# A change to a kernel

A Trainium2 kernel in raw Bass. Each change is traced through the code before it is run; then its result is given, and at the end why.

## The inputs

From the reference program:

~~~python
kernel_name = 'mk_metaformer_d4_conv_nchw256_r4_b13ede'
~~~

The reference program's inputs, by name, type and shape:

~~~text
x: float32 [4, 64, 16, 16]
L0_conv_fc_w: float32 [64, 64]
L0_conv_fc_b: float32 [64]
L0_conv_dist_w: float32 [16, 64]
L0_conv_bn_gamma: float32 [64]
L0_conv_bn_beta: float32 [64]
L0_ffn_router_w: float32 [8, 64]
L0_ffn_w1: float32 [8, 682, 64]
L0_ffn_w2: float32 [8, 64, 682]
L0_ffn_w3: float32 [8, 682, 64]
L1_conv_Wq: float32 [64, 64]
L1_conv_Wk: float32 [16, 64]
L1_conv_Wv: float32 [16, 64]
L1_conv_gamma_q: float32 [64]
L1_conv_beta_q: float32 [64]
L1_conv_gamma_v: float32 [16]
L1_conv_beta_v: float32 [16]
L1_conv_pos_w: float32 [16, 1, 7, 7]
L1_conv_pos_b: float32 [16]
L1_ffn_Wr: float32 [64, 8]
L1_ffn_br: float32 [8]
L1_ffn_W1: float32 [8, 64, 128]
L1_ffn_b1: float32 [8, 128]
L1_ffn_W2: float32 [8, 128, 64]
L1_ffn_b2: float32 [8, 64]
L1_ffn_gamma: float32 [64]
L1_ffn_beta: float32 [64]
L2_conv_w_qkv: float32 [384, 64, 3, 3]
L2_conv_head_scale: float32 [8]
L2_conv_w_out: float32 [64, 128, 1, 1]
L2_conv_gamma: float32 [64]
L2_conv_beta: float32 [64]
L2_ffn_gate_w: float32 [64, 8]
L2_ffn_gate_b: float32 [8]
L2_ffn_w1: float32 [8, 64, 256]
L2_ffn_b1: float32 [8, 256]
L2_ffn_w2: float32 [8, 256, 64]
L2_ffn_b2: float32 [8, 64]
L3_conv_w_l: float32 [32, 64, 3, 3]
L3_conv_s_l: float32 [32]
L3_conv_o_l: float32 [32]
L3_conv_w_r: float32 [32, 64, 3, 3]
L3_conv_s_r: float32 [32]
L3_conv_o_r: float32 [32]
L3_conv_w_t: float32 [32, 64, 3, 3]
L3_conv_s_t: float32 [32]
L3_conv_o_t: float32 [32]
L3_conv_w_b: float32 [32, 64, 3, 3]
L3_conv_s_b: float32 [32]
L3_conv_o_b: float32 [32]
L3_conv_w2: float32 [64, 32, 3, 3]
L3_conv_s2: float32 [64]
L3_conv_o2: float32 [64]
L3_conv_w1: float32 [64, 64, 1, 1]
L3_conv_s1: float32 [64]
L3_conv_o1: float32 [64]
L3_ffn_W_gat: float32 [64, 16]
L3_ffn_att_src: float32 [4, 4]
L3_ffn_att_dst: float32 [4, 4]
L3_ffn_b_gat: float32 [16]
L3_ffn_ln_gamma: float32 [16]
L3_ffn_ln_beta: float32 [16]
L3_ffn_W1: float32 [4, 64, 128]
L3_ffn_b1: float32 [4, 128]
L3_ffn_W2: float32 [4, 128, 64]
L3_ffn_b2: float32 [4, 64]
L3_ffn_edge_index: int32 [2, 262144]
~~~

## The kernel

This version passes the check below. Parts that the changes do not touch are left out, as marked.

~~~python
from contextlib import ExitStack
import numpy as np
import concourse.bass as bass
from concourse import mybir
F32 = mybir.dt.float32
F32R = mybir.dt.float32r
F16 = mybir.dt.float16
I32 = mybir.dt.int32
ALU = mybir.AluOpType
ACT = mybir.ActivationFunctionType
AX = mybir.AxisListType
P = 128
C = 64
B, HH, WW = 4, 16, 16
N = HH * WW
T = B * N
NB = T // P
HALF = 512
# ... lines 19 to 21 left out
        self.sem, self.n, self.base = sem, 0, 0
# ... lines 23 to 31 left out
class Shared:
    def __init__(self, nc, ctx):
        self.nc, self.ctx, self.sems, self.norms, self.backs, self.pads = nc, ctx, {}, 0, 0, 0
        self.dve_step = Chain(self.sem("dve_step"))
        self.act_step = Chain(self.sem("act_step"))
        sb = lambda name, shape: ctx.enter_context(nc.sbuf_tensor(name, shape, F32))
# ... lines 38 to 41 left out
        self.stat = sb("stat", [P, 4, NB])
        self.XT = sb("XT", [C + 1, T])
        self.Y = sb("Y", [C, T])
        self.Y2 = sb("Y2", [P, HALF])
        self.ident = sb("ident", [P, P])
        self.PS = ctx.enter_context(nc.psum_tensor("PS", [P, 8, HALF], F32))
    def sem(self, name):
        if name not in self.sems:
            self.sems[name] = self.nc.alloc_semaphore(name)
        return self.sems[name]
    def retire(self):
        kept = ("dve_step", "act_step", "norm_", "y_", "padded_zero", "early_", "l3k_")
# ... lines 54 to 56 left out
def over(ap, shape):
    return ap.unsqueeze(2).broadcast_to(shape)
def norm_vector(v, m, eps):
    k = m.norms + 1
    do = lambda ins: m.dve_step(v, ins)
    var, dev, rdev = (m.stat[:, j, :] for j in range(1, 4))
# ... lines 63 to 69 left out
    v.tensor_scalar(var.unsqueeze(2), m.moments[:, :, 7:8], eps, None, ALU.add).then_inc(m.sem("norm_var"), 1)
    do(v.tensor_tensor(m.Xn[:], m.X[:], m.moments[:, :, 6:7].broadcast_to(full), ALU.subtract))
    v.wait_ge(m.sem("norm_dev"), k)
# ... lines 73 to 75 left out
def norm_scalar(a, m):
    k = m.norms + 1
    a.wait_ge(m.sem("norm_var"), k)
    a.activation(m.stat[:, 2, :], m.stat[:, 1, :], ACT.Sqrt).then_inc(m.sem("norm_dev"), 1)
    for h in range(2):
        a.wait_ge(m.sem("norm_turned"), 2 * (k - 1) + h + 1)
        a.copy(m.XT[0:C, h * HALF:(h + 1) * HALF], m.PS[0:C, h, :]).then_inc(m.sem("norm_xt"), 1)
def image_copy(eng, m, padded, b, low):
    src = m.PS[0:C, b // 2, (b % 2) * N:(b % 2 + 1) * N].rearrange("c (h w) -> c h w", h=HH)
    dst = padded[low * C:(low + 1) * C, b, 1 - low:1 - low + HH, 1:1 + WW]
    return eng.copy(dst, src) if b < 2 else eng.tensor_copy(dst, src)
def images_scalar(a, m, padded):
    k = m.norms + 1
    a.wait_ge(m.sem("norm_var"), k)
    a.activation(m.stat[:, 2, :], m.stat[:, 1, :], ACT.Sqrt).then_inc(m.sem("norm_dev"), 1)
    a.wait_ge(m.sem("padded_zero"), m.pads + 1)
    a.wait_ge(m.sem("norm_turned"), 2 * (k - 1) + 1)
    for b in range(2):
        for low in range(2):
            image_copy(a, m, padded, b, low).then_inc(m.sem("norm_first"), 1)
    a.copy(m.XT[0:C, 0:HALF], m.PS[0:C, 0, :]).then_inc(m.sem("norm_xt"), 1)
def images_vector(v, m, padded):
    k = m.norms + 1
    v.wait_ge(m.sem("padded_zero"), m.pads + 1)
    v.wait_ge(m.sem("norm_turned"), 2 * (k - 1) + 2)
    for b in range(2, B):
        for low in range(2):
            image_copy(v, m, padded, b, low).then_inc(m.sem("norm_second"), 1)
    v.tensor_copy(m.XT[0:C, HALF:T], m.PS[0:C, 1, :]).then_inc(m.sem("norm_xt"), 1)
def images_tensor(t, m):
    k = m.norms + 1
    t.wait_ge(m.sem("norm_out"), k)
    for j in range(NB):
        last = t.transpose(m.PS[0:C, j // 4, (j % 4) * P:(j % 4 + 1) * P], m.Xn[:, j, :], m.ident[:])
# ... lines 110 to 116 stand in the diff
        last = t.transpose(m.PS[0:C, j // 4, (j % 4) * P:(j % 4 + 1) * P], m.Xn[:, j, :], m.ident[:])
        if j % 4 == 3:
            last.then_inc(m.sem("norm_turned"), 1)
def norm_tensor(t, m):
    turn_tensor(t, m)
    t.wait_ge(m.sem("norm_xt"), 2 * (m.norms + 1))
def high_scalar(a, m, xs):
    k = m.norms + 1
    a.wait_ge(m.sem("norm_var"), k)
    a.activation(m.stat[:, 2, :], m.stat[:, 1, :], ACT.Sqrt).then_inc(m.sem("norm_dev"), 1)
    for h in range(2):
        a.wait_ge(m.sem("norm_turned"), 2 * (k - 1) + h + 1)
        a.copy(xs[0:C, h * HALF:(h + 1) * HALF], m.PS[0:C, h, :]).then_inc(m.sem("norm_xt"), 1)
def low_vector(v, m, xs, h, sem):
    part = slice(h * HALF, (h + 1) * HALF)
    v.wait_ge(m.sem("norm_xt"), 2 * m.norms + h + 1)
    v.tensor_tensor(xs[C:2 * C, part], m.PS[0:C, h, :], xs[0:C, part], ALU.subtract).then_inc(sem, 1)
def back_tensor(t, m, stacked=False):
    t.wait_ge(m.sem("y_ready"), m.backs + 1)
    if stacked:
        for j in range(NB // 2):
            last = t.transpose(m.PS[:, 7, j * P:(j + 1) * P], m.Y2[:, j * P:(j + 1) * P], m.ident[:])
    else:
        for j in range(NB):
            last = t.transpose(m.PS[:, 7, j * C:(j + 1) * C], m.Y[:, j * P:(j + 1) * P], m.ident[0:C, 0:C])
# ... lines 142 to 151 left out
def batch_stats_vector(v, m, rows, src, stats, agg, eps, gamma, beta, scale, shift, tag):
    do = lambda ins: m.dve_step(v, ins)
    for j, s in enumerate(src):
        do(v.bn_stats(stats[0:rows, j, :], s))
    do(v.bn_aggr(agg[0:rows, 0:2], stats[0:rows, 0:len(src), :]))
# ... lines 157 to 161 left out
    v.tensor_tensor(shift, beta, agg[0:rows, 5:6], ALU.subtract).then_inc(m.sem(tag + "_affine"), 1)
    v.wait_ge(m.sem(tag + "_affine"), 1)
def batch_stats_scalar(a, m, rows, agg, tag):
    a.wait_ge(m.sem(tag + "_var"), 1)
    a.activation(agg[0:rows, 3:4], agg[0:rows, 2:3], ACT.Sqrt).then_inc(m.sem(tag + "_dev"), 1)
def softmax_vector(v, m, p, rows, blocks, mx, tag, k):
# ... lines 168 to 170 left out
    v.tensor_tensor(p, p, over(mx, shape), ALU.subtract).then_inc(m.sem(tag + "_less_max"), 1)
# ... lines 172 to 189 left out
def load_stage(nc, m, w):
    with ExitStack() as ctx:
# ... lines 192 to 195 left out
        def _(sp):
            sp.dma_start(m.ident[:], w["ident"]).then_inc(loaded, 16)
            sp.dma_start(xc[:].rearrange("c (b n) -> c b n", b=B), w["x"]).then_inc(loaded, 16)
            sp.dma_start(m.XT[C:C + 1, :], w["ones"]).then_inc(loaded, 16)
            sp.wait_ge(loaded, 48)
        @block.tensor
        def _(t):
            t.wait_ge(loaded, 48)
            for j in range(NB):
                last = t.transpose(m.PS[:, 0, j * C:(j + 1) * C], xc[:, j * P:(j + 1) * P], m.ident[0:C, 0:C])
# ... lines 206 to 210 left out
EMB, NEAR = 16, 24
FAR2 = float(np.nextafter(np.float32(100.0), np.float32(200.0)))
DIST_ROWS = 64 + EMB
def l0_conv_stage(nc, m, w, ew):
    k = m.norms + 1
    with ExitStack() as ctx:
        sb = lambda name, shape: ctx.enter_context(nc.sbuf_tensor("l0c_" + name, shape, F32))
        dist_w, fc_w, bn = sb("dist_w", [C, EMB]), sb("fc_w", [C + 1, C]), sb("bn", [C, 2])
# ... lines 219 to 228 left out
        S = lambda name: m.sem("l0c_" + name)
# ... lines 230 to 232 left out
        def _(sp):
            sp.dma_start(dist_w[:], w["l0_dist_w"]).then_inc(S("w"), 16)
            sp.dma_start(fc_w[:], w["l0_fc_w"]).then_inc(S("w"), 16)
            sp.dma_start(bn[:], w["l0_bn"]).then_inc(S("w"), 16)
# ... lines 237 to 239 left out
        def _(g):
            ew.ready(g)
            for k, buf in enumerate((left, right)):
# ... lines 243 to 251 left out
        def _(a):
            norm_scalar(a, m)
            for h in range(2):
                half = slice(h * HALF, (h + 1) * HALF)
# ... lines 256 to 258 left out
                a.copy(right[0:EMB, half], m.PS[0:EMB, h, :]).then_inc(S("rows"), 1)
                a.mul(left[0:EMB, half], m.PS[0:EMB, h, :], 2.0).then_inc(S("rows"), 1)
                a.activation(left[32:32 + EMB, half], m.PS[0:EMB, h, :], ACT.Square).then_inc(S("rows"), 1)
                a.activation(right[64:64 + EMB, half], m.PS[0:EMB, h, :], ACT.Square).then_inc(S("rows"), 1)
            a.wait_ge(S("lin"), 1)
            a.copy(lin[:, :, 0:C], m.PS[:, 6, :].rearrange("p (n c) -> p n c", n=NB)).then_inc(S("lin_sb"), 1)
            for b in range(B):
                a.wait_ge(S("inc_turned"), b + 1)
                a.copy(incT[:, 2 * b:2 * b + 2, :], m.PS[:, 2 + b, :].rearrange("p (a n) -> p a n", a=2)).then_inc(S("incT"), 1)
            batch_stats_scalar(a, m, C, agg, "l0c_bn")
            a.activation(agg[:, 7:8], m.ident[0:C, 0:1], ACT.Silu).then_inc(S("table"), 1)
            a.wait_ge(S("rdev"), 1)
            a.activation(aff[:, 0:1], bn[:, 0:1], ACT.Copy, scale=agg[:, 4:5]).then_inc(S("scale"), 1)
# ... lines 272 to 274 left out
            a.activation(aff[:, 1:2], agg[:, 5:6], ACT.Identity, bias=bn[:, 1:2], scale=-1.0).then_inc(S("scale"), 1)
# ... lines 276 to 280 left out
        def _(t):
            norm_tensor(t, m)
            t.wait_ge(S("w"), 48)
            for h in range(2):
                t.matmul(m.PS[0:EMB, h, :], dist_w[:], m.XT[0:C, h * HALF:(h + 1) * HALF], start=True, stop=True).then_inc(S("emb"), 1)
# ... lines 286 to 298 left out
            t.transpose(m.PS[:, 7, 0:P], m.ident[:], m.ident[:]).then_inc(S("eye"), 1)
# ... lines 300 to 337 left out
        def _(v):
# ... lines 339 to 343 left out
            def nearest(b):
# ... lines 345 to 347 left out
                for r in range(NEAR // 8):
                    src = near if r == 0 else work
# ... lines 350 to 404 left out
HP = -(-HID // -(-HID // P))
HT = [(j * HP, min(HP, HID - j * HP)) for j in range(-(-HID // HP))]
RAWS = 2
RING0, HIDS, LAG = 3, 6, 4
class L0Weights:
    def __init__(self, nc, ctx, m):
        sb = lambda name, shape, dt=F32: ctx.enter_context(nc.sbuf_tensor("l0w_" + name, shape, dt))
        self.m = m
        self.hi, self.lo = sb("hi", [2 * C, E0, 2, HID], F32R), sb("lo", [2 * C, E0, 2, HID], F32R)
# ... lines 414 to 417 left out
        sb = lambda name, shape: ctx.enter_context(nc.sbuf_tensor("l0w_" + name, shape, F32))
        self.raw = [sb(f"raw{s}", [2 * C, 2, HID]) for s in range(RAWS)]
        self.w2 = sb("w2", [P, E0, len(HT), C])
    def sem(self, name):
        return self.m.sem("early_" + name)
    def load(self, sp, w):
        S, full, tail = self.sem, HT[:-1], HT[-1]
        sp.wait_ge(S("w2_zero"), 1)
        for e in range(E0):
            if e >= RAWS:
                sp.wait_ge(S("split"), e - RAWS + 1)
            for k, name in enumerate(("l0_w1", "l0_w3")):
                for r in range(2):
                    sp.dma_start(self.raw[e % RAWS][r * C:(r + 1) * C, k, :], w[name][e]).then_inc(S(f"raw{e % RAWS}"), 16)
# ... lines 432 to 440 left out
    def split(self, g):
        S = self.sem
        for e in range(E0):
            raw, hi, lo = self.raw[e % RAWS], self.hi[:, e], self.lo[:, e]
            g.wait_ge(S(f"raw{e % RAWS}"), 64 * (e // RAWS + 1))
            g.tensor_tensor(hi, raw[:], self.zeros[:].unsqueeze(2).broadcast_to([2 * C, 2, HID]), ALU.add).then_inc(S("hi"), 1)
            g.wait_ge(S("hi"), 2 * e + 1)
            g.tensor_tensor(lo, raw[:], hi, ALU.subtract).then_inc(S("split"), 1)
            w2, high, low = self.w2[0:HP, e], self.w2p[0:HP, e, :, 0:C], self.w2p[0:HP, e, :, C:2 * C]
            g.wait_ge(S(f"w2_{e}"), 32)
            g.tensor_tensor(high, w2, self.zeros[0:HP, 0:1].unsqueeze(2).broadcast_to([HP, len(HT), C]), ALU.add).then_inc(S("hi"), 1)
            g.wait_ge(S("hi"), 2 * e + 2)
            g.tensor_tensor(low, w2, high, ALU.subtract).then_inc(S("split2"), 1)
def l0_ffn_stage(nc, m, w, ew):
    with ExitStack() as ctx:
        sb = lambda name, shape, dt=F32: ctx.enter_context(nc.sbuf_tensor("l0f_" + name, shape, dt))
# ... lines 457 to 465 left out
        S = lambda name: m.sem("l0f_" + name)
# ... lines 467 to 483 left out
        def _(g):
            def add(e, h):
                g.wait_ge(S("part"), 2 * e + h + 1)
                if e == 0:
                    g.tensor_tensor(acc[:, h, :], part[:, h, :], ew.zeros[:, 0:1].broadcast_to([P, HALF]), ALU.add).then_inc(S("acc"), 1)
# ... lines 489 to 491 left out
            for q, (e, h, j) in enumerate(steps):
                k = HT[j][1]
                if not by_dve[q]:
# ... lines 495 to 497 left out
                    g.tensor_tensor(hid_lo[0:k, q % HIDS, :], hid[0:k, q % HIDS, :], hid_hi[0:k, q % HIDS, :], ALU.subtract).then_inc(S("low_pool"), 1)
# ... lines 499 to 561 left out
        def _(a):
            norm_scalar(a, m)
            a.wait_ge(m.sem("norm_xt"), 2 * m.norms + 2)
# ... lines 565 to 568 left out
            def high(q):
# ... lines 570 to 595 left out
        def _(v):
# ... lines 597 to 627 left out
            v.tensor_tensor(fold[:], m.ident[:, 0:C], m.ident[:, C:2 * C], ALU.add).then_inc(S("fold"), 1)
            norm_vector(v, m, 1e-5)
            v.wait_ge(S("xs"), 1)
            v.tensor_tensor(xs[C:2 * C, :], m.XT[0:C, :], xs[0:C, :], ALU.subtract).then_inc(S("xs"), 1)
# ... lines 632 to 635 left out
            for r, (kind, at) in enumerate(slots[1:], 1):
# ... lines 637 to 642 left out
                elif kind == "gate":
# ... lines 644 to 651 left out
                    if at == E0 - 1:
                        for h, done in enumerate((S("acc"), m.sem("y_ready"))):
                            v.wait_ge(S("acc"), 2 * (E0 - 1) + h)
                            v.tensor_tensor(acc[:, h, :], acc[:, h, :], part[:, h, :], ALU.add).then_inc(done, 1)
                else:
# ... lines 657 to 662 left out
                    if at and by_dve[at - 1]:
# ... lines 664 to 666 left out
                        v.tensor_tensor(hid_lo[0:kb, b % HIDS, :], hid[0:kb, b % HIDS, :], hid_hi[0:kb, b % HIDS, :], ALU.subtract).then_inc(S("low_dve"), 1)
# ... lines 668 to 674 left out
def l1_conv_stage(nc, m, w):
    with ExitStack() as ctx:
        sb = lambda name, shape, dt=F32: ctx.enter_context(nc.sbuf_tensor("l1c_" + name, shape, dt))
        raw7, raw = sb("raw7", [2 * C, VD]), sb("raw", [2 * C, 7, P])
        hi7, lo7, hi, lo = sb("hi7", [2 * C, VD], F32R), sb("lo7", [2 * C, VD], F32R), sb("hi", [2 * C, 7, P], F32R), sb("lo", [2 * C, 7, P], F32R)
# ... lines 680 to 693 left out
        S = lambda name: m.sem("l1c_" + name)
        rows_of = lambda j: VD if j == 0 else P
        bank = lambda j: 2 + 2 * (j % 3)
# ... lines 697 to 699 left out
        def _(sp):
            for k in range(2):
                half = slice(k * C, (k + 1) * C)
                sp.dma_start(raw7[half], w["l1_wv7"]).then_inc(S("raw7"), 16)
                sp.dma_start(raw[half, 0:2, :], w["l1_wv"]).then_inc(S("raw"), 16)
                sp.dma_start(raw[half, 2:6, :], w["l1_wq"]).then_inc(S("raw"), 16)
                sp.dma_start(raw[half, 6, :], w["l1_wk"]).then_inc(S("raw"), 16)
            for dst, src in ((bn6[:, 0:2, :], "l1_bnv"), (bn6[:, 2:6, :], "l1_bnq"), (bn7[:, 0, :], "l1_bnv7")):
                sp.dma_start(dst, w[src]).then_inc(S("bn"), 16)
            for dst, src in ((pos_w, "l1_pos_w"), (pos_b, "l1_pos_b"), (pick, "l1_pick")):
                sp.dma_start(dst[:], w[src]).then_inc(S("w"), 16)
            sp.wait_ge(S("vimg"), B)
            for r in range(R1):
                sp.dma_start(vrow[r * VD:(r + 1) * VD], vimg[:, :, r:r + HH, :]).then_inc(S("vrow"), 16)
        @block.gpsimd
        def _(g):
# ... lines 716 to 720 left out
            for k, (whole, high, low) in enumerate(((raw7[:], hi7[:], lo7[:]), (raw[:, 0:2, :], hi[:, 0:2, :], lo[:, 0:2, :]))):
                if k == 1:
                    g.wait_ge(S("raw"), 96)
                nothing = zeros[:, 0:1] if k == 0 else zeros[:, 0:1].unsqueeze(2)
                g.tensor_tensor(high, whole, nothing.broadcast_to(whole.shape), ALU.add).then_inc(S("hi"), 1)
                g.wait_ge(S("hi"), k + 1)
                g.tensor_tensor(low, whole, high, ALU.subtract).then_inc(S("split"), 1)
            g.wait_ge(S("high"), 1)
            g.tensor_tensor(lo[:, 2:7, :], raw[:, 2:7, :], hi[:, 2:7, :], ALU.subtract).then_inc(S("split"), 1)
        @block.tensor
        def _(t):
# ... lines 732 to 759 left out
            for j in range(7):
                t.wait_ge(S("split"), 1 if j == 0 else 2 if j < 3 else 3)
                if j == 3:
                    project(0, P, (hi[:, 6, :], lo[:, 6, :])).then_inc(S("key"), 1)
# ... lines 764 to 766 left out
                project(bank(j), rows_of(j), (hi7[:], lo7[:]) if j == 0 else (hi[:, j - 1, :], lo[:, j - 1, :])).then_inc(S("proj"), 1)
# ... lines 768 to 777 left out
        def _(a):
            high_scalar(a, m, xs)
            a.wait_ge(S("raw"), 96)
            a.copy(hi[:, 2:7, :], raw[:, 2:7, :]).then_inc(S("high"), 1)
            def take(j):
                a.wait_ge(S("proj"), j + 1)
                a.copy(proj[:, j - 1, :].rearrange("p (k f) -> p k f", k=2), m.PS[:, bank(j):bank(j) + 2, :]).then_inc(S("taken"), 1)
            def deviations(part, tag):
                a.wait_ge(S(tag + "_var"), 1)
                a.activation(part[:, :, 3:4], part[:, :, 2:3], ACT.Sqrt).then_inc(S(tag + "_dev"), 1)
# ... lines 788 to 823 left out
        def _(v):
# ... lines 825 to 828 left out
            v.wait_ge(S("bn"), 48)
            def statistics(j, agg):
# ... lines 831 to 835 left out
                for h in range(2):
                    src = proj[:, j - 1, h * HALF:(h + 1) * HALF] if j else m.PS[0:rows, bank(0) + h, :]
# ... lines 838 to 840 left out
            def affine(agg, aff, bn, tag):
# ... lines 842 to 847 left out
                v.tensor_tensor(aff[:, :, 1:2], bn[:, :, 1:2], agg[:, :, 5:6], ALU.subtract).then_inc(S(tag + "_affine"), 1)
# ... lines 849 to 884 left out
def l1_ffn_stage(nc, m, w, codes):
    with ExitStack() as ctx:
        sb = lambda name, shape, dt=F32: ctx.enter_context(nc.sbuf_tensor("l1f_" + name, shape, dt))
        wr, br = sb("wr", [C, E1]), sb("br", [B, E1])
        raw, b1 = sb("raw", [2 * C, E1, F1]), sb("b1", [F1, E1])
        hi, lo = sb("hi", [2 * C, E1, F1], F32R), sb("lo", [2 * C, E1, F1], F32R)
# ... lines 891 to 905 left out
        S = lambda name: m.sem("l1f_" + name)
        codes.packing(nc, ctx)
        nw = 8
        bank = lambda j: (2, 3, 1, 7)[j % 4]
# ... lines 910 to 912 left out
        def _(sp):
            for k in range(2):
                sp.dma_start(raw[k * C:(k + 1) * C, :, :], w["l1_w1"]).then_inc(S("raw"), 16)
            for dst, src in ((wr, "l1_wr"), (br, "l1_br"), (b1, "l1_b1"), (w2, "l1_w2"), (b2, "l1_b2"),
                             (lnw, "l1_ln"), (pickb, "pick4"), (ones, "ones4")):
                sp.dma_start(dst[:], w[src]).then_inc(S("w"), 16)
            codes.load(sp, w)
        @block.gpsimd
        def _(g):
# ... lines 922 to 924 left out
            g.wait_ge(S("raw"), 32)
            for k in range(2):
                part = slice(k * E1 // 2, (k + 1) * E1 // 2)
                shape = [2 * C, E1 // 2, F1]
                g.tensor_tensor(hi[:, part, :], raw[:, part, :], zeros[:, 0:1].unsqueeze(2).broadcast_to(shape), ALU.add).then_inc(S("hi"), 1)
                g.wait_ge(S("hi"), k + 1)
                g.tensor_tensor(lo[:, part, :], raw[:, part, :], hi[:, part, :], ALU.subtract).then_inc(S("split"), 1)
        @block.tensor
        def _(t):
            def up(j):
# ... lines 935 to 938 left out
                for part in (hi, lo):
                    last = t.matmul(m.PS[:, bank(j), :], part[:, e, :], xs[:, h * HALF:(h + 1) * HALF], start=(part is hi), stop=(part is lo))
# ... lines 941 to 953 left out
            t.transpose(m.PS[0:E1, 4, 0:B], rt[:, 0, 0:E1], m.ident[0:B, 0:B])
# ... lines 955 to 964 left out
            for j, (h, e) in enumerate(steps):
# ... lines 966 to 972 left out
        def _(a):
            def gelu(j):
                h, e = steps[j]
                a.wait_ge(S("up"), j + 1)
                a.activation(hid[:, j, :], m.PS[:, bank(j), :], ACT.Gelu, bias=b1[:, e:e + 1]).then_inc(S("hid"), 1)
            norm_scalar(a, m)
            a.wait_ge(m.sem("norm_xt"), 2 * m.norms + 2)
            a.copy(xs[0:C, :], m.XT[0:C, :]).then_inc(S("xs"), 1)
# ... lines 981 to 985 left out
            a.copy(gateT[:], m.PS[0:E1, 4, 0:B]).then_inc(S("gateT"), 1)
            a.wait_ge(S("b2g"), 1)
            m.act_step(a, a.copy(b2g[:], m.PS[:, 6, 0:B // 2]))
# ... lines 989 to 995 left out
            a.activation(m.stat[:, 2, :], m.stat[:, 1, :], ACT.Sqrt).then_inc(S("dev"), 1)
        @block.vector
        def _(v):
# ... lines 999 to 1001 left out
            v.wait_ge(m.sem("norm_xt"), 2 * m.norms + 2)
            do(v.tensor_reduce(mean[:], m.XT[0:C, :].rearrange("c (b n) -> c b n", b=B), AX.X, ALU.add))
            v.tensor_scalar(mean[:], mean[:], 1.0 / N, None, ALU.mult).then_inc(S("mean"), 1)
            v.wait_ge(S("xs"), 1)
            v.tensor_tensor(xs[C:2 * C, :], m.XT[0:C, :], xs[0:C, :], ALU.subtract).then_inc(S("xs"), 1)
# ... lines 1007 to 1021 left out
            v.tensor_tensor(rt[:, 0, 0:E1], rt[:, 0, 0:E1], mx[:].broadcast_to([B, E1]), ALU.subtract).then_inc(S("less_top"), 1)
# ... lines 1023 to 1034 left out
            mean8, var8, dev8, rdev8 = (m.stat[:, j, :] for j in range(4))
            full = [P, NB, C]
            turned, view = turned_result(m, True)
            do(v.tensor_tensor(view(R), view(m.Xn), turned, ALU.add))
            do(v.tensor_reduce(mean8, R[:], AX.X, ALU.add))
            do(v.tensor_scalar(mean8, mean8, 1.0 / C, None, ALU.mult))
            do(v.tensor_tensor(R[:], R[:], over(mean8, full), ALU.subtract))
# ... lines 1042 to 1047 left out
            do(v.tensor_tensor(R[:], R[:], lnw[:, 0:1, :].broadcast_to(full), ALU.mult))
            do(v.tensor_tensor(R[:], R[:], lnw[:, 1:2, :].broadcast_to(full), ALU.add))
            do(v.tensor_tensor(m.X[:], m.X[:], R[:], ALU.add))
    m.norms += 1
    m.backs += 1
HEADS2, D2 = 8, 16
INNER2 = HEADS2 * D2
PADH, PADW = HH + 2, WW + 2
TAPS = [(dy, dx) for dy in range(3) for dx in range(3)]
PAIRS = [(dy, dx) for dy in (0, 2) for dx in range(3)]
QUAD = 32
# ... lines 1059 to 1065 stand in the diff
        far = sb("far", [P, HEADS2, 2 * N])
# ... lines 1067 to 1074 stand in the diff
        root, root_hi, root_b = sb("root", [P, 2, T]), sb("root_hi", [P, 2, T], F32R), sb("root_b", [P, 2, T])
# ... lines 1076 to 1081 stand in the diff
        S = lambda name: m.sem("l2c_" + name)
        nw = 6 + 16
        quads = [(p, b) for p in range(2) for b in range(B)]
        n = 2 * len(quads)
        head_of = lambda r, p: 2 * r + p
# ... lines 1087 to 1097 stand in the diff
            for p in range(2):
                for r in range(4):
                    g = head_of(r, p)
                    rows = slice(QUAD * r, QUAD * (r + 1))
                    sp.dma_start(same[:, p, rows], w["head"][:, g, 0:QUAD]).then_inc(S("w"), 16)
# ... lines 1103 to 1123 stand in the diff
                t.wait_ge(S("squares"), x + 1)
                if c >= 2:
                    t.wait_ge(S("root"), c - 1)
                if c == 1:
                    t.wait_ge(S("rz"), 1)
                for h in range(2):
# ... lines 1130 to 1139 stand in the diff
                r, p = g // 2, g % 2
                for j in range(2):
                    last = t.matmul(m.PS[QUAD * r:QUAD * (r + 1), 5, p * N:(p + 1) * N], ones[:], pb[:, g, j * N:(j + 1) * N],
                                    start=(j == 0), stop=(j == 1), tile_position=(0, QUAD * r))
# ... lines 1144 to 1156 stand in the diff
            def sums(u):
                p, b = quads[u // 2]
                t.wait_ge(S("norms"), 3 + p)
                if u:
                    t.wait_ge(S("log"), u)
                else:
                    t.wait_ge(S("root"), 4)
                for z in range(2):
                    for r in (2 * (u % 2), 2 * (u % 2) + 1):
                        rows = slice(QUAD * r, QUAD * r + 4)
                        at = b * N + z * P
                        last = t.matmul(m.PS[:, 4 + r % 2, z * N:(z + 1) * N], norms[0][rows, p, at:at + P], norms[1][rows, p, b * N:(b + 1) * N],
                                        start=True, stop=True, tile_position=(QUAD * r, 0))
                last.then_inc(S("den"), 1)
            def scores(k):
# ... lines 1172 to 1177 left out
                for z in range(2):
                    for r in range(4):
                        rows = slice(QUAD * r, QUAD * (r + 1))
# ... lines 1181 to 1198 left out
            for j in range(NB):
                last = t.transpose(m.PS[:, 6 + j // 4, (j % 4) * P:(j % 4 + 1) * P], vc[:, j * P:(j + 1) * P], m.ident[:])
# ... lines 1201 to 1207 left out
                if k:
                    values(k - 1)
                if 2 * k + 4 < n:
                    sums(2 * k + 4)
            values(len(quads) - 1)
            t.wait_ge(S("log"), n)
            for h in range(2):
                t.wait_ge(S("o"), len(quads) - 2 + 2 * h)
                for p in range(2):
                    last = t.matmul(m.PS[0:C, 4 + h, :], wo[:, p, :], o[:, p, h * HALF:(h + 1) * HALF], start=(p == 0), stop=(p == 1))
                last.then_inc(S("out"), 1)
# ... lines 1219 to 1225 stand in the diff
            for g in range(HEADS2):
                a.activation(pb[:, g], far[:, g], ACT.Exp).then_inc(S("pb"), 1)
            flat = lambda x: x.rearrange("p (k f) -> p k f", k=2)
            a.wait_ge(S("conv"), 2)
            a.activation(flat(k2[:]), m.PS[:, 2:4, :], ACT.Square).then_inc(S("squares"), 1)
            for p in range(2):
                a.activation(flat(kz[:, p, :]), m.PS[:, 2:4, :], ACT.Copy, scale=parity[:, p:p + 1]).then_inc(S("k_done"), 1)
            a.wait_ge(S("ones"), 2)
            def root_of(c):
                x, p = roots[c]
                a.wait_ge(S("sums"), c + 1)
                if c >= 2:
                    a.wait_ge(S("norms"), c - 1)
                a.activation(flat(root[:, c % 2, :]), m.PS[:, root_bank(c):root_bank(c) + 2, :], ACT.Sqrt, bias=smooth[:, 0:1]).then_inc(S("root"), 1)
                a.wait_ge(S("root"), c + 1)
                a.copy(root_hi[:, c % 2, :], root[:, c % 2, :]).then_inc(S("root_hi"), 1)
# ... lines 1242 to 1244 left out
            a.activation(flat(q2[:]), m.PS[:, 0:2, :], ACT.Square).then_inc(S("squares"), 1)
# ... lines 1246 to 1248 left out
            def log(u):
                a.wait_ge(S("den"), u + 1)
                if u >= R:
                    a.wait_ge(S("wgt"), u - R + 1)
                a.activation(den[:, u % R], m.PS[:, 4:6, :], ACT.Ln, bias=smooth[:, 0:1]).then_inc(S("log"), 1)
            def weight(u):
# ... lines 1255 to 1257 left out
                a.activation(wgt[:, u % W], den[:, u % R], ACT.Exp).then_inc(S("wgt"), 1)
# ... lines 1259 to 1262 left out
                if u + 3 < n:
                    log(u + 3)
            batch_stats_scalar(a, m, C, agg, "l2c_bn")
            a.wait_ge(m.sem("l2c_bn_affine"), 1)
            for h in range(2):
                ins = a.activation(m.Y[:, h * HALF:(h + 1) * HALF], m.PS[0:C, 4 + h, :], ACT.Relu, bias=aff[0:C, 1:2], scale=aff[0:C, 0:1])
                ins.then_inc(m.sem("y_ready"), 1) if h else m.act_step(a, ins)
        @block.vector
        def _(v):
            do = lambda ins: m.dve_step(v, ins)
            v.memset(ones[:], 1.0).then_inc(S("ones"), 1)
# ... lines 1274 to 1280 stand in the diff
            do(v.tensor_scalar(hs[:], hs[:], 0.4 - 0.003, 0.003, ALU.mult, ALU.add))
            do(v.tensor_tensor(hs[:], hs[:], hs[:], ALU.mult))
            do(v.tensor_scalar(hs[:], hs[:], -2.0, None, ALU.mult))
            do(v.reciprocal(hs[:], hs[:]))
            for g in range(HEADS2):
                v.tensor_scalar(far[:, g], dis[:], hs[:, g:g + 1], None, ALU.mult).then_inc(S("far"), 1)
            for x in range(2):
                high = (row[:, 0:2], row[:, 0:3:2])[x]
                low = (row[:, 2:4], row[:, 1:4:2])[x]
                do(v.tensor_tensor(sign[:, x, 1:2], low[:, 0:1], low[:, 1:2], ALU.add))
                do(v.tensor_tensor(sign[:, x, 0:1], high[:, 0:1], high[:, 1:2], ALU.add))
                do(v.tensor_tensor(sign[:, x, 0:1], sign[:, x, 0:1], sign[:, x, 1:2], ALU.subtract))
# ... lines 1293 to 1296 left out
            def split_rows(c):
                x, p = roots[c]
                v.wait_ge(S("root"), c + 1)
                if c >= 2:
                    v.wait_ge(S("norms"), c - 1)
                do(v.tensor_scalar(root_b[:, c % 2, :], root[:, c % 2, :], sign[:, x, 1:2], None, ALU.mult))
                v.wait_ge(S("root_hi"), c + 1)
                v.scalar_tensor_tensor(out=norms[x][:, p, :], in0=root_hi[:, c % 2, :], scalar=sign[:, x, 0:1], in1=root_b[:, c % 2, :],
                                       op0=ALU.mult, op1=ALU.add).then_inc(S("norms"), 1)
# ... lines 1306 to 1339 left out
            batch_stats_vector(v, m, C, [m.PS[0:C, 4, :], m.PS[0:C, 5, :]], stats, agg, 1e-5,
                               bn[0:C, 0:1], bn[0:C, 1:2], aff[0:C, 0:1], aff[0:C, 1:2], "l2c_bn")
            back_vector(v, m)
    m.norms += 1
    m.backs += 1
    m.pads += 1
# ... lines 1346 to 1348 left out
def l2_ffn_stage(nc, m, w, codes):
    with ExitStack() as ctx:
        sb = lambda name, shape, dt=F32: ctx.enter_context(nc.sbuf_tensor("l2f_" + name, shape, dt))
        gw = sb("gw", [C + 1, E2])
        raw, w2, b1, b2 = sb("raw", [2 * C, E2, F2]), sb("w2", [P, E2, 2, C]), sb("b1", [P, E2, 2]), sb("b2", [E2, C])
        hi, lo = sb("hi", [2 * C, E2, F2], F32R), sb("lo", [2 * C, E2, F2], F32R)
# ... lines 1355 to 1365 left out
        S = lambda name: m.sem("l2f_" + name)
# ... lines 1367 to 1369 left out
        rows = lambda h: slice(h * C, (h + 1) * C)
        half = lambda h: slice(h * HALF, (h + 1) * HALF)
# ... lines 1372 to 1377 left out
        def _(sp):
            for dst, src in ((gw, "l2_gw"), (b1, "l2_b1")):
                sp.dma_start(dst[:], w[src]).then_inc(S("w_first"), 16)
            for r in range(2):
                sp.dma_start(raw[r * C:(r + 1) * C, :, :], w["l2_w1"]).then_inc(S("raw"), 16)
            for dst, src in ((w2, "l2_w2"), (b2, "l2_b2")):
                sp.dma_start(dst[:], w[src]).then_inc(S("w"), 16)
            sp.dma_start(pick32[:], w["sel16"][0:E2]).then_inc(S("pick32"), 16)
        @block.gpsimd
        def _(g):
# ... lines 1388 to 1391 left out
            for j, x in enumerate((0.0, 10000.0, -10000.0)):
                g.memset(fill[:, j:j + 1], x).then_inc(S("const"), 1)
            g.wait_ge(S("zeros"), 1)
            g.wait_ge(S("raw"), 32)
            for e in range(E2):
                g.tensor_tensor(hi[:, e, :], raw[:, e, :], zeros[:, 0:1].broadcast_to([2 * C, F2]), ALU.add).then_inc(S("hi"), 1)
                g.wait_ge(S("hi"), e + 1)
                g.tensor_tensor(lo[:, e, :], raw[:, e, :], hi[:, e, :], ALU.subtract).then_inc(S("split"), 1)
# ... lines 1400 to 1403 left out
        def _(t):
            norm_tensor(t, m)
            t.wait_ge(S("w_first"), 32)
            for j in range(NB):
                last = t.matmul(m.PS[:, 0, j * E2:(j + 1) * E2], m.XT[:, j * P:(j + 1) * P], gw[:], start=True, stop=True)
            last.then_inc(S("logits"), 1)
            def ups(p):
                for q in (2 * p, 2 * p + 1):
# ... lines 1412 to 1416 left out
                    for part in (hi, lo):
# ... lines 1418 to 1437 left out
            for p in range(pairs):
# ... lines 1439 to 1441 left out
                if p == 4:
# ... lines 1443 to 1445 left out
                    last.then_inc(S("turned"), 1)
# ... lines 1447 to 1466 left out
        def _(a):
            norm_scalar(a, m)
            a.wait_ge(m.sem("norm_xt"), 2 * m.norms + 2)
            a.copy(xs[0:C, :], m.XT[0:C, :]).then_inc(S("xs"), 1)
            softmax_scalar(a, m, prob[:, :, 0:E2], "l2f", 1)
            a.wait_ge(S("w_first"), 32)
            for q, (e, j, h) in enumerate(steps):
# ... lines 1474 to 1477 left out
                if q == 8:
                    a.wait_ge(S("turned"), 1)
                    a.copy(probT[:].rearrange("e (k f) -> e k f", k=2), m.PS[0:E2, 0:2, :]).then_inc(S("probT"), 1)
                for e in mask_after.get(q, ()):
                    a.wait_ge(S("mask"), e + 1)
                    a.copy(wide[:, e, :], m.PS[:, e % 2, :]).then_inc(S("wide"), 1)
        @block.vector
        def _(v):
# ... lines 1486 to 1488 left out
            v.wait_ge(m.sem("norm_xt"), 2 * m.norms + 2)
            v.wait_ge(S("xs"), 1)
            v.tensor_tensor(xs[C:2 * C, :], m.XT[0:C, :], xs[0:C, :], ALU.subtract).then_inc(S("xs"), 1)
# ... lines 1492 to 1534 left out
AGO = 2
# ... lines 1536 to 1549 left out
class Codes:
    def __init__(self, nc, ctx, m):
        sb = lambda name, shape, dt=F32: ctx.enter_context(nc.sbuf_tensor("l3k_" + name, shape, dt))
# ... lines 1553 to 1565 left out
        sb = lambda name, shape, dt: ctx.enter_context(nc.sbuf_tensor("l3k_" + name, shape, dt))
# ... lines 1567 to 1570 left out
    def sem(self, name):
        return self.m.sem("l3k_" + name)
# ... lines 1573 to 1576 left out
        S, do, go, edge, code, key = self.sem, lambda ins: self.m.dve_step(v, ins), self.m.dve_step.go_on, self.edge, self.code, self.key
# ... lines 1578 to 1618 left out
    def hist_tensor(self, t, part):
        t.wait_ge(self.sem("hot"), 2 * FINE)
        high, low = (self.hot[:, x].rearrange("p d n -> p (d n)") for x in range(2))
# ... lines 1622 to 1626 left out
        S, do, go, m = self.sem, lambda ins: self.m.dve_step(v, ins), self.m.dve_step.go_on, self.m
# ... lines 1628 to 1635 left out
        S, do, go, m = self.sem, lambda ins: self.m.dve_step(v, ins), self.m.dve_step.go_on, self.m
# ... lines 1637 to 1654 left out
    def most_tensor(self, t):
        S, m = self.sem, self.m
# ... lines 1657 to 1662 left out
        t.transpose(m.PS[0:1, 7, P:2 * P], self.most[:, 1:2], m.ident[:]).then_inc(S("most_turned"), 1)
    def rounds_vector(self, v):
        S, do, m, top, rounds = self.sem, lambda ins: self.m.dve_step(v, ins), self.m, self.top, self.rounds
# ... lines 1666 to 1673 left out
def l3_conv(nc, m, w, codes):
    with ExitStack() as ctx:
        sb = lambda name, shape: ctx.enter_context(nc.sbuf_tensor("l3c_" + name, shape, F32))
        w4, w2, w1 = sb("w4", [P, len(PAIRS), P]), sb("w2", [P, 9, C]), sb("w1", [C, C])
        so4, so = sb("so4", [P, 2]), sb("so", [P, 4])
        xp, pp = sb("xp", [P, B, PADH, PADW]), sb("pp", [P, B, PADH, PADW])
# ... lines 1680 to 1682 left out
        S = lambda name: m.sem("l3c_" + name)
# ... lines 1684 to 1697 left out
        def _(sp):
            for dst, src in ((w4, "l3_w4"), (w2, "l3_w2"), (w1, "l3_w1"), (so4, "l3_so4"), (keep, "keep")):
                sp.dma_start(dst[:], w[src]).then_inc(S("w"), 16)
# ... lines 1701 to 1703 left out
        def _(g):
            g.memset(xp[:], 0.0).then_inc(m.sem("padded_zero"), 1)
            g.wait_ge(m.sem("padded_zero"), m.pads + 1)
# ... lines 1707 to 1718 left out
            t.wait_ge(m.sem("norm_xt"), 2 * (m.norms + 1))
# ... lines 1720 to 1755 left out
        def _(v):
# ... lines 1757 to 1762 left out
            for h in range(2):
                half = slice(h * HALF, (h + 1) * HALF)
# ... lines 1765 to 1798 left out
def l3_edges(nc, m, w, codes, countT, r):
    with ExitStack() as ctx:
        sb = lambda name, shape, dt=F32: ctx.enter_context(nc.sbuf_tensor("l3e_" + name, shape, dt))
# ... lines 1802 to 1815 left out
        S = lambda name: m.sem("l3e_" + name)
# ... lines 1817 to 1830 left out
        def _(g):
# ... lines 1832 to 1839 left out
            for s in range(SEGS - 1):
                for h in range(2):
                    half = slice(h * HALF, (h + 1) * HALF)
# ... lines 1843 to 1845 left out
        def _(v):
# ... lines 1847 to 1933 left out
            for h in range(2):
                half = slice(h * HALF, (h + 1) * HALF)
# ... lines 1936 to 1952 left out
        def _(t):
# ... lines 1954 to 1963 left out
            def segment(s):
                bank = lambda h: m.PS[:, 2 * (s % AGO) + h, :]
# ... lines 1966 to 2052 left out
        sb = lambda name, shape, dt=F32: ctx.enter_context(nc.sbuf_tensor("l3r_" + name, shape, dt))
# ... lines 2054 to 2056 left out
        self.adT, self.hi, self.pair = sb("adT", [16, T], F32R), sb("hi", [P, NB, 8], F32R), sb("pair", [P, NB, 16])
        self.hf, self.ad = sb("hf", [P, NB, HEADS3, QUAD]), sb("ad", [P, NB, 8])
        self.low, self.neg = sb("low", [P, NB, HEADS3]), sb("neg", [P, NB, HEADS3])
# ... lines 2060 to 2070 left out
def l3_attend(nc, m, w, ctx, countT, r, out):
    sb = lambda name, shape: ctx.enter_context(nc.sbuf_tensor("l3f_" + name, shape, F32))
# ... lines 2073 to 2075 left out
    hf, ad, low, neg, top, plain, adT, pair, pick16, vecs = r.hf, r.ad, r.low, r.neg, r.top, r.plain, r.adT, r.pair, r.pick16, r.vecs
# ... lines 2077 to 2087 left out
    S = lambda name: m.sem("l3f_" + name)
# ... lines 2089 to 2097 left out
        for dst, src in ((w2[:], w["l3_fw2"]), (b2[:], w["l3_fb2"].unsqueeze(0))):
# ... lines 2099 to 2231 left out
        def turn(i, u, last=False):
# ... lines 2233 to 2314 left out
    for j, (dy, dx) in enumerate(PAIRS):
        for low in range(2):
# ... lines 2317 to 2319 left out
def layout(i):
# ... lines 2321 to 2367 left out
    wo = np.zeros((2, 4, QUAD, C), f)
# ... lines 2369 to 2377 left out
    dy, dx = (yy[:, None] - yy[None]) / f(HH), (xx[:, None] - xx[None]) / f(WW)
# ... lines 2379 to 2411 left out
~~~

## The check

Each version is built for the chip and then run in the instruction-level simulator with its race detector on. The run must end, and the outputs must be finite and agree with the reference within bounds. A version can fail by a data race, a semaphore race, a deadlock, NaN or inf, wrong values, a read of memory that it has not written, or a refusal by the build. The simulator fills memory that was never written with NaN and refuses most reads of bytes that still belong to an earlier tile.

## Change 1, to the kernel above

~~~diff
--- before.py
+++ after.py
@@ -110,7 +110,7 @@
         if j % 4 == 3:
             last.then_inc(m.sem("norm_turned"), 1)
 def image_wait(t, m, h):
-    t.wait_ge(m.sem("norm_second" if h else "norm_first"), B * (m.pads + 1))
+    t.wait_ge(m.sem("norm_second" if h else "norm_first"), B)
 def turn_tensor(t, m):
     t.wait_ge(m.sem("norm_out"), m.norms + 1)
     for j in range(NB):
@@ -1059,7 +1059,8 @@
 def l2_conv_stage(nc, m, w, codes):
     with ExitStack() as ctx:
         sb = lambda name, shape, dt=F32: ctx.enter_context(nc.sbuf_tensor("l2c_" + name, shape, dt))
-        wqkv, wo, bn = sb("wqkv", [P, len(PAIRS), 3, P]), sb("wo", [P, 2, C]), sb("bn", [P, 2])
+        hi = sb("hi", [P, 3, 9, P], F32R)
+        wo, bn = sb("wo", [P, 2, C]), sb("bn", [P, 2])
         hs, parity = sb("hs", [P, HEADS2]), sb("parity", [P, 2])
         same = sb("same", [P, 2, P])
         dis = sb("dis", [P, 2 * N])
@@ -1067,8 +1068,10 @@
         pb = sb("pb", [P, HEADS2, 2 * N])
         ones, smooth = sb("ones", [P, QUAD]), sb("smooth", [P, 1])
         rz = sb("rz", [P, 2, N])
-        xp = sb("xp", [P, B, PADH, PADW])
-        q, q2, k2 = sb("q", [P, T]), sb("q2", [P, T]), sb("k2", [P, T])
+        xp = sb("xp", [P, B, PADH, PADW], F32R)
+        blank = sb("blank", [P, 2])
+        q, k2, lo_v = sb("q", [P, T]), sb("k2", [P, T]), sb("lo", [C, 9, P], F32R)
+        q2 = k2
         kz = sb("kz", [P, 2, T])
         vc, vt = sb("vc", [P, T]), sb("vt", [P, NB, HEADS2, QUAD])
         row, sign = sb("row", [P, 4]), sb("sign", [P, 2, 2])
@@ -1076,6 +1079,9 @@
         norms = [sb("kn", [P, 2, T], F32R), sb("qn", [P, 2, T], F32R)]
         R, W = 4, 2
         den, wgt, att = sb("den", [P, R, 2, 2 * N]), sb("wgt", [P, W, 2, 2 * N]), sb("att", [P, R, 2, 2 * N])
+        raw = den[:].rearrange("p r z n -> p (r z n)")[:, 0:27 * P].rearrange("p (z t o) -> p z t o", z=3, t=9)
+        room = lambda x: x[0:C].rearrange("p x n -> p (x n)")[:, 0:9 * P].rearrange("p (t o) -> p t o", t=9)
+        lo = (room(norms[1]), room(root_hi), lo_v[:])
         codes.kept = att[:].rearrange("p r z n -> p (r z n)")[:, 0:PER]
         o = root_b
         stats, agg, aff = sb("stats", [P, 2, 6]), sb("agg", [P, 8]), sb("aff", [P, 2])
@@ -1087,11 +1093,15 @@
         heads = lambda x, u: x[:, head_of(2 * (u % 2), quads[u // 2][0]):head_of(2 * (u % 2) + 1, quads[u // 2][0]) + 1:2, :]
         roots = [(x, p) for x in range(2) for p in range(2)]
         root_bank = lambda c: (6, 4)[c % 2]
+        turned = lambda b: m.PS[0:C, b // 2, (b % 2) * N:(b % 2 + 1) * N].rearrange("c (h w) -> c h w", h=HH)
         block = ctx.enter_context(nc.Block())
         @block.sync
         def _(sp):
             for z in (1, 0, 2):
-                sp.dma_start(wqkv[:, :, z, :], w["l2_wqkv"][:, :, z, :]).then_inc(S(f"w_conv{z}"), 16)
+                for half in range(2):
+                    for dy in range(3):
+                        src = w["l2_wqkv"][(dy % 2) * C:(dy % 2 + 1) * C, 3 * (dy // 2):3 * (dy // 2) + 3, z, :]
+                        sp.dma_start(raw[half * C:(half + 1) * C, z, 3 * dy:3 * dy + 3, :], src).then_inc(S(f"w_conv{z}"), 16)
             for dst, src in ((hs, "l2_hs"), (dis, "dis"), (parity, "parity")):
                 sp.dma_start(dst[:], w[src]).then_inc(S("w_first"), 16)
             sp.dma_start(bn[:], w["l2_bn"]).then_inc(S("w"), 16)
@@ -1103,21 +1113,29 @@
                     sp.dma_start(wo[rows, p, :], w["l2_wo"][QUAD * (g % 4):QUAD * (g % 4 + 1), g // 4, :]).then_inc(S("w"), 16)
         @block.gpsimd
         def _(g_):
-            g_.memset(xp[:], 0.0).then_inc(m.sem("padded_zero"), 1)
+            g_.memset(blank[:], 0.0).then_inc(S("blank"), 1)
+            g_.wait_ge(S("blank"), 1)
+            g_.tensor_copy(xp[:].rearrange("p b h w -> p (b h w)"), blank[:, 0:1].broadcast_to([P, B * PADH * PADW])).then_inc(m.sem("padded_zero"), 1)
             g_.wait_ge(m.sem("padded_zero"), m.pads + 1)
             g_.memset(vt[:], 0.0).then_inc(S("vt_zero"), 1)
             g_.wait_ge(S("vt_zero"), 1)
+            for j, z in enumerate((1, 0, 2)):
+                g_.wait_ge(S("high"), j + 1)
+                g_.tensor_tensor(lo[z], raw[0:C, z], hi[0:C, z], ALU.subtract).then_inc(S("low"), 1)
             g_.wait_ge(S("far"), HEADS2)
             for u in range(n):
                 g_.wait_ge(S("log"), u + 1)
                 g_.tensor_tensor(den[:, u % R], heads(far, u), den[:, u % R], ALU.subtract).then_inc(S("exponent"), 1)
         @block.tensor
         def _(t):
-            images_tensor(t, m)
+            turn_tensor(t, m)
             def conv(z, h, bank):
-                for j, (dy, dx) in enumerate(PAIRS):
-                    last = t.matmul(m.PS[:, bank, :], wqkv[:, j, z, :], xp[:, 2 * h:2 * h + 2, dy:dy + HH, dx:dx + WW],
-                                    start=(j == 0), stop=(j == len(PAIRS) - 1))
+                images = slice(2 * h, 2 * h + 2)
+                for j, (dy, dx) in enumerate(TAPS):
+                    t.matmul(m.PS[:, bank, :], hi[:, z, j, :], xp[:, images, dy:dy + HH, dx:dx + WW], start=(j == 0), stop=False)
+                t.wait_ge(S("low"), 1 + (1, 0, 2).index(z))
+                for j, (dy, dx) in enumerate(TAPS):
+                    last = t.matmul(m.PS[:, bank, :], lo[z][:, j, :], xp[0:C, images, dy:dy + HH, dx:dx + WW], start=False, stop=(j == len(TAPS) - 1))
                 last.then_inc(S("conv"), 1)
             def norm_rows(c):
                 x, p = roots[c]
@@ -1130,10 +1148,10 @@
                     last = t.matmul(m.PS[:, root_bank(c) + h, :], same[:, p, :], (k2, q2)[x][:, h * HALF:(h + 1) * HALF], start=True, stop=True)
                 last.then_inc(S("sums"), 1)
             for h in range(2):
-                image_wait(t, m, h)
-                t.wait_ge(S("w_conv1"), 16)
+                t.wait_ge(S("image_high"), 2 * h + 2)
+                t.wait_ge(S("image_low"), 2 * h + 2)
+                t.wait_ge(S("high"), 1)
                 conv(1, h, 2 + h)
-            t.wait_ge(m.sem("norm_xt"), 2 * (m.norms + 1))
             t.wait_ge(S("pb"), HEADS2)
             t.wait_ge(S("ones"), 1)
             for g in range(HEADS2):
@@ -1144,13 +1162,13 @@
             last.then_inc(S("z"), 1)
             t.wait_ge(S("w"), 16 * (1 + 16))
             norm_rows(0)
-            t.wait_ge(S("w_conv0"), 16)
+            t.wait_ge(S("high"), 2)
             conv(0, 0, 0)
             norm_rows(1)
             conv(0, 1, 1)
             norm_rows(2)
             t.wait_ge(S("k_done"), 2)
-            t.wait_ge(S("w_conv2"), 16)
+            t.wait_ge(S("high"), 3)
             conv(2, 0, 2)
             norm_rows(3)
             conv(2, 1, 3)
@@ -1219,7 +1237,23 @@
             back_tensor(t, m)
         @block.scalar
         def _(a):
-            images_scalar(a, m, xp)
+            k = m.norms + 1
+            a.wait_ge(m.sem("norm_var"), k)
+            a.activation(m.stat[:, 2, :], m.stat[:, 1, :], ACT.Sqrt).then_inc(m.sem("norm_dev"), 1)
+            def round_high(z):
+                a.wait_ge(S(f"w_conv{z}"), 96)
+                a.copy(hi[:, z], raw[:, z]).then_inc(S("high"), 1)
+            round_high(1)
+            a.wait_ge(m.sem("padded_zero"), m.pads + 1)
+            for b in range(B):
+                if b % 2 == 0:
+                    a.wait_ge(m.sem("norm_turned"), 2 * (k - 1) + b // 2 + 1)
+                a.copy(xp[0:C, b, 1:1 + HH, 1:1 + WW], turned(b)).then_inc(S("image_high"), 1)
+                if b % 2:
+                    a.wait_ge(S("image_high"), b + 1)
+                    a.copy(m.XT[0:1, 0:1], m.ident[0:1, 0:1]).then_inc(m.sem("norm_xt"), 1)
+            round_high(0)
+            round_high(2)
             a.wait_ge(S("w_first"), 48)
             a.activation(hs[:], hs[:], ACT.Exp, scale=-1.0).then_inc(S("minus_exp"), 1)
             a.wait_ge(S("far"), HEADS2)
@@ -1274,7 +1308,10 @@
             v.memset(smooth[:], 1e-4).then_inc(S("ones"), 1)
             do(v.tensor_reduce(row[:], m.ident[:].rearrange("p (r j) -> p j r", r=4)[:, 0:4, :], AX.X, ALU.add))
             norm_vector(v, m, 1e-6)
-            images_vector(v, m, xp)
+            v.wait_ge(m.sem("padded_zero"), m.pads + 1)
+            for b in range(B):
+                v.wait_ge(S("image_high"), 2 * (b // 2) + 2)
+                v.tensor_tensor(xp[C:2 * C, b, 1:1 + HH, 1:1 + WW], turned(b), xp[0:C, b, 1:1 + HH, 1:1 + WW], ALU.subtract).then_inc(S("image_low"), 1)
             v.wait_ge(S("minus_exp"), 1)
             do(v.tensor_scalar(hs[:], hs[:], 1.0, None, ALU.add))
             do(v.reciprocal(hs[:], hs[:]))
~~~

### Trace

1. Hunks in order.
 - `image_wait` drops `(m.pads + 1)`; it touches `norm_first` and `norm_second`.
 - Allocation: `wqkv` goes; `hi` [P,3,9,P] F32R comes.
 - `xp` becomes F32R; `blank` and `lo_v` are new; `q2 = k2`.
 - `raw` is a view of `den`; `lo[0]` is a view of `norms[1]`, `lo[1]` of `root_hi`.
 - SP: six DMAs per z into `raw`.
 - Pool: zeroing by copy, then three `lo` subtractions.
 - PE: `turn_tensor`, conv of 9 high taps plus 9 low taps, waits on `image_high`, `image_low`, `high`, `low`; the `norm_xt` wait is removed.
 - ACT: `round_high`, image copies, tiny `XT` copies. DVE: low halves of the images.

2. Weight loads. The old layout puts dy+low on partitions `low*C`, with `PAIRS` rows 0 and 2.
 - dy=0 takes rows 0:64, pairs 0:3. dy=1 takes rows 64:128, pairs 0:3. dy=2 takes rows 0:64, pairs 3:6.
 - Each goes to `raw[.., z, 3*dy:3*dy+3, :]`, which is the `TAPS` order. Shapes are [64,3,128] on both sides.
 - Two halves times three dy give 6 DMAs, 96 increments, and `wait_ge(S(f"w_conv{z}"), 96)` takes the full sum. One semaphore per z, so no partial fill misleads.

3. View bounds. `den` holds 4·2·512 = 4096 floats; `raw` needs 27·128 = 3456. `norms[1]` and `root_hi` hold 2048 each; `room` takes 1152. Inside.

4. Is the arithmetic the same convolution? `xp[0:C]` holds the rounded image, and `xp[C:2C]` holds `turned(b)` minus it, both at 1:17, 1:17. `hi` has the same weights on both halves, so the K=128 pass gives hi·(xh+xl). The K=64 pass adds lo·xh. Only lo·xl is lost. The shifted lower copy is gone, and nine taps replace six pairs. `start=(j == 0)` stands once and nothing else writes the bank before the last tap, so the accumulation bits survive the mid-group wait.

5. Zeroing. `blank` is set, `S("blank")` 1 is waited for, and 1296 = 4·18·18 elements are copied. ACT and DVE both wait for `padded_zero` at `m.pads + 1` before writing interiors. The borders stay zero in both halves.

6. Images, by hand. ACT b=0: waits `norm_turned` 2(k-1)+1, copies from bank 0, `image_high` 1. b=1: `image_high` 2, waits 2, tiny copy, `norm_xt` +1. b=2: waits for the second turn, bank 1, 3. b=3: 4, `norm_xt` +1.
 DVE b=0 and b=1 wait for 2, when ACT has left bank 0; b=2 and b=3 wait for 4, when ACT has left bank 1. PE writes bank 1 during the bank 0 reads only. No two engines share a bank.
 Operands: one PSUM input, one SBUF input from partition 0, output from 64; `low_vector` has that form. The PSUM page permits one PSUM tensor input.

7. The removed `norm_xt` wait. Who keeps `conv(0, 0, 0)` and `conv(0, 1, 1)` off banks 0 and 1 while they are read? Before `conv(1, 1, 3)` PE waits for `image_high` 4 and `image_low` 4, which cover all eight reads. That closes it. The count of `norm_xt` remains two per norm, so later `2 * m.norms + ...` waits stay right. XT[0,0] is overwritten, and the next `norm_scalar` rewrites `XT[0:C]`. No printed line of this stage reads XT. The two tiny copies are separated by the wait on `image_high` 4, and ScalarE's queue is strict FIFO by the Trainium skill's PSUM page.

8. `lo[1]` over `root_hi`. Pool writes it after `high` 1; PE reads it in both `conv(1, ..)` after `low` 1. ACT first writes `root_hi` in `root_of(0)`, after `sums` 1, set by `norm_rows(0)`, which PE issues after `conv(1, 1, 3)`. The TensorE page says matmuls complete in program order, so those reads are over.

9. `lo[0]` over `norms[1]`. The readers are `conv(0,0,0)` and `conv(0,1,1)`. DVE writes `norms[1]` only for c=2 and 3, after `root` 3; `root_of(2)` needs `sums` 3, from `norm_rows(2)`, which follows `conv(0,1,1)`. For c=0 and 1 it writes `norms[0]`. Ordered.

10. `raw` over `den`. ACT's `log(0)` waits for `den` 1 from `sums(0)`, which itself waits for `root` 4, hence for `norm_rows(3)`. PE issues that after `conv(2, 0, 2)`, whose `wait_ge(S("low"), 3)` means Pool has finished the last read of `raw`. ACT's reads precede through `high` 3. The first write of `den` therefore comes after every reader. `codes.kept` lies on `att`, not on `den`.

11. `q2 = k2`. ACT squares K into it; `norm_rows(0)` and `norm_rows(1)` read it. The Q square reads banks 0 and 1, so it needs the fourth `conv` increment; its wait stands in left-out lines 1242 to 1244, untouched. That increment comes from `conv(0,1,1)`, issued after `norm_rows(1)`. `norm_rows(2)` then waits for `squares` 2. The aliasing holds, given that wait.

12. Could waits close a cycle? ACT: `norm_var`, DMA, `padded_zero`, `norm_turned`, DMA, `w_first`. Pool: `blank`, `padded_zero`, `high` 1, 2, 3, `far`. DVE: `norm_dev` (ACT issues the Sqrt first), images, `minus_exp`. PE needs `low` 1, then `pb`, which needs `far` and Exp. Inside ACT's rounds the waits are on SP's DMAs only, and SP waits on nothing printed; the waits ahead of them, `norm_var`, `padded_zero` and `norm_turned`, are met by DVE, Pool and PE before any of them waits for `high` or `low`. Index 1 + (1,0,2).index(z) gives 1 for z=1, 2 for z=0, 3 for z=2, matching Pool's order. No cycle.

13. `image_wait` with B. The second-layer stage raises `norm_first` and `norm_second` no more, so the only later padded stage starts from zero and adds 2·2 = 4 = B, if it uses the image helpers; its call sites are left out. `padded_zero` still rises once per stage, matching `m.pads`.

14. Space. Added 13824 + 4608 + 8, freed 9216 + 4096: growth of 5128 bytes. The printed buffers of the stage come to about 173 KB and the shared ones to about 17 KB; the `l3k_` sizes are not printed, so the total cannot be formed. Against about 208 KiB usable there is some room.

15. Legality. ACT copies and Pool subtractions into F32R occur elsewhere in the kernel, and Pool touches only SBUF here. The moving AP is [K,2,16,16], 512 columns, one bank. Odd dx starts are 4-byte aligned, which meets the element alignment rule; the Trainium skill does not say more for float32r.

16. Weighing. No fault was found. The riskiest new access is Pool's read of `raw` inside `den`, closed by `t.wait_ge(S("low"), 1 + (1, 0, 2).index(z))` ahead of `norm_rows(3)` and `sums(0)`. What remains is the unseen space total and the unseen call sites of `image_wait`. The forecast is a pass.

Verdict before the run: it passes the check (chance of passing: 82 in 100).

### Result

The version passed the check.

## Why change 1 passed

A near version deadlocked:

~~~text
DeadlockException: Deadlock detected!
simulate(): machine quiescent with 48 timeline(s) still parked — deadlock:
  core 0 I-5616: parked on SemWait { wait: SyncWait { sync_type: semaphore, id: 119, ant_name: Some("norm_first"), wait_mode: sem_ge_imm, wait_value: Some(8), wait_reg: None }, receive_overhead_ns: 29 }
  core 0 I-5699: parked on SemWait { wait: SyncWait { sync_type: semaphore, id: 126, ant_name: Some("l3c_branch"), wait_mode: sem_ge_imm, wait_value: Some(1), wait_reg: None }, receive_overhead_ns: 8 }
[cut]
~~~

From that version to this one:

~~~diff
--- before.py
+++ after.py
@@ -111,5 +111,5 @@
             last.then_inc(m.sem("norm_turned"), 1)
 def image_wait(t, m, h):
-    t.wait_ge(m.sem("norm_second" if h else "norm_first"), B * (m.pads + 1))
+    t.wait_ge(m.sem("norm_second" if h else "norm_first"), B)
 def turn_tensor(t, m):
     t.wait_ge(m.sem("norm_out"), m.norms + 1)
~~~

The easiest place to break was the count on `norm_first`. The old stage ran `images_scalar`, which raised it by 2·2 = 4. The new `l2_conv_stage` does its own image copies and raises `S("image_high")` and `S("image_low")` instead, so it adds nothing to `norm_first` or `norm_second`. It still does `m.pads += 1`. The later padded stage, `l3_conv`, therefore meets `m.pads` at 1 while `norm_first` stands at 0.

The near version kept `B * (m.pads + 1)`, which is 4·2 = 8. Its message shows exactly that: `norm_first`, `wait_value: Some(8)`, parked. At most 4 increments come, so the wait can never be met; `l3c_branch` is parked as well, likely downstream of it. With `B` the wait asks for 4, which one stage's four copies supply.

`padded_zero` is different: the new stage still raises it once, through `g_.tensor_copy(...)`, so `m.pads + 1` stays right there.

The deciding rule, that a `wait_ge` value must not exceed what its semaphore's remaining producers add, comes from the code and the message. The simulator's pass settles nothing about the chip.

The trace in hindsight. Step 13 decided it: the increments are 2·2 = 4 = `B`. It hedged because the call sites are left out; the near message, waiting on `norm_first` beside `l3c_branch`, supports that use in `l3_conv`.

Step 6 is loosely worded in "PE writes bank 1 during the bank 0 reads only": only bank 0 reads can overlap the bank 1 transposes, but PE may also finish those transposes before any read begins. The separation holds through the waits.

Step 11 rested on left-out lines, as it said. Step 14's sum is right, 18440 − 13312 = 5128, but its stage totals were estimates; the build settles that space suffices. The pass also settles the float32r operands for the checker, not the chip.

To carry over. When a stage stops using shared helpers that raise a semaphore, recount every later wait on it whose value is computed from a stage counter that the stage still advances.
